# Attention phase: the weight waits and Vector prologue at the start, and the last two batches' second normalisation, LSTM operand preparation and PSUM banks at the end

A Trainium2 kernel in raw Bass, reviewed for correctness before it was run.

## The reference

~~~python
import numpy as np
import jax
import jax.numpy as jnp
def _softmax(x, axis=-1):
    return jax.nn.softmax(x, axis=axis)
def _gelu(x):
    return jax.nn.gelu(x, approximate=True)
def _silu(x):
    return jax.nn.silu(x)
def _sigmoid(x):
    return jax.nn.sigmoid(x)
def _layernorm(x, axis=-1, eps=1e-05):
    m = jnp.mean(x, axis=axis, keepdims=True)
    v = jnp.var(x, axis=axis, keepdims=True)
    return (x - m) / jnp.sqrt(v + eps)
def _scatter_add(tgt, idx, src, axis=0):
    return tgt.at[idx].add(src)
def _segment_sum(src, seg, n):
    return jax.ops.segment_sum(src, seg, n)
kernel_name = 'mk_adj_ffn_d2_adj_r2_1b211c'
def setup_inputs(seed: int=0):
    np.random.seed(seed)
    _w = jnp.asarray
    def _rec_inputs():
        import jax
        import jax.numpy as jnp
        _gk = jax.random.key(seed)
        x = 7.22e-05 + 1 * jax.random.normal(jax.random.fold_in(_gk, 1), (32, 256, 256), jnp.float32)
        _w = (1.0 + jnp.arange(256, dtype=jnp.float32)) ** (-0.5)
        _w = _w / _w.mean()
        _pij = jnp.clip(0.0625 * _w[:, None] * _w[None, :], 0.0, 1.0)
        _a = jax.random.uniform(jax.random.fold_in(_gk, 2), (32, 256, 256)) < _pij
        adj = _a.astype(jnp.int32)
        return (x, adj)
    x, adj = _rec_inputs()
    def _L0_gnn_setup():
        import jax, jax.numpy as jnp
        import numpy as np
        EMBED_DIM = 256
        N_HEADS = 8
        HEAD_DIM = EMBED_DIM // N_HEADS
        NEG_INF = -1000000000.0
        key = jax.random.key(seed)
        ks = jax.random.split(key, 10)
        bs, n_agents = (64, 128)
        inputs = jax.random.normal(ks[0], (bs, n_agents, EMBED_DIM), dtype=jnp.float32)
        adj = jax.random.randint(ks[1], (bs, n_agents, n_agents), 0, 2, dtype=jnp.int32)
        s = 1.0 / np.sqrt(EMBED_DIM)
        Wq = jax.random.normal(ks[2], (EMBED_DIM, EMBED_DIM), dtype=jnp.float32) * s
        Wk = jax.random.normal(ks[3], (EMBED_DIM, EMBED_DIM), dtype=jnp.float32) * s
        Wv = jax.random.normal(ks[4], (EMBED_DIM, EMBED_DIM), dtype=jnp.float32) * s
        Wo = jax.random.normal(ks[5], (EMBED_DIM, EMBED_DIM), dtype=jnp.float32) * s
        bq = jnp.zeros((EMBED_DIM,), jnp.float32)
        bk = jnp.zeros((EMBED_DIM,), jnp.float32)
        bv = jnp.zeros((EMBED_DIM,), jnp.float32)
        bo = jnp.zeros((EMBED_DIM,), jnp.float32)
        return {'inputs': inputs, 'adj': adj, 'Wq': Wq, 'bq': bq, 'Wk': Wk, 'bk': bk, 'Wv': Wv, 'bv': bv, 'Wo': Wo, 'bo': bo}
    _L0_gnn_all = _L0_gnn_setup()
    _L0_gnn_in = {k: v for k, v in _L0_gnn_all.items() if k in ('Wq', 'bq', 'Wk', 'bk', 'Wv', 'bv', 'Wo', 'bo')}
    del _L0_gnn_all
    def _L0_ffn_setup():
        import jax, jax.numpy as jnp
        import numpy as np
        INPUT_SIZE = 256
        HIDDEN_SIZE = 256
        key = jax.random.key(seed)
        ks = jax.random.split(key, 9)
        B, T, I, H = (64, 256, INPUT_SIZE, HIDDEN_SIZE)
        scale = 1.0 / np.sqrt(I + H)
        x = jax.random.normal(ks[0], (B, T, I), dtype=jnp.float32)
        def lin(kw, kb):
            W = jax.random.uniform(kw, (I + H, H), minval=-scale, maxval=scale, dtype=jnp.float32)
            b = jax.random.uniform(kb, (H,), minval=-scale, maxval=scale, dtype=jnp.float32)
            return (W, b)
        W_f, b_f = lin(ks[1], ks[2])
        W_i, b_i = lin(ks[3], ks[4])
        W_c, b_c = lin(ks[5], ks[6])
        W_o, b_o = lin(ks[7], ks[8])
        return {'x': x, 'W_f': W_f, 'b_f': b_f, 'W_i': W_i, 'b_i': b_i, 'W_c': W_c, 'b_c': b_c, 'W_o': W_o, 'b_o': b_o}
    _L0_ffn_all = _L0_ffn_setup()
    _L0_ffn_in = {k: v for k, v in _L0_ffn_all.items() if k in ('W_f', 'b_f', 'W_i', 'b_i', 'W_c', 'b_c', 'W_o', 'b_o')}
    del _L0_ffn_all
    def _L1_gnn_setup():
        import jax, jax.numpy as jnp
        import numpy as np
        L = 3
        D = 256
        B, N = (8, 512)
        EPS = 1e-05
        def layernorm(x, gamma, beta):
            mu = jnp.mean(x, axis=-1, keepdims=True)
            var = jnp.var(x, axis=-1, keepdims=True)
            return (x - mu) * jax.lax.rsqrt(var + EPS) * gamma + beta
        key = jax.random.key(seed)
        ks = jax.random.split(key, 12)
        s = 1.0 / np.sqrt(D)
        node_features = jax.random.normal(ks[0], (B, N, D), dtype=jnp.float32)
        adjacency_matrix = jax.random.randint(ks[1], (B, N, N), 0, 2, dtype=jnp.int32)
        return {'node_features': node_features, 'adjacency_matrix': adjacency_matrix, 'attn_w': jax.random.normal(ks[2], (L, 2 * D), dtype=jnp.float32) * (1.0 / np.sqrt(2 * D)), 'attn_b': jax.random.normal(ks[3], (L,), dtype=jnp.float32) * 0.01, 'W1': jax.random.normal(ks[4], (L, D, 4 * D), dtype=jnp.float32) * s, 'b1': jnp.zeros((L, 4 * D), dtype=jnp.float32), 'W2': jax.random.normal(ks[5], (L, 4 * D, D), dtype=jnp.float32) * (1.0 / np.sqrt(4 * D)), 'b2': jnp.zeros((L, D), dtype=jnp.float32), 'g1': jnp.ones((L, D), dtype=jnp.float32), 'beta1': jnp.zeros((L, D), dtype=jnp.float32), 'g2': jnp.ones((L, D), dtype=jnp.float32), 'beta2': jnp.zeros((L, D), dtype=jnp.float32)}
    _L1_gnn_all = _L1_gnn_setup()
    _L1_gnn_in = {k: v for k, v in _L1_gnn_all.items() if k in ('attn_w', 'attn_b', 'W1', 'b1', 'W2', 'b2', 'g1', 'beta1', 'g2', 'beta2')}
    del _L1_gnn_all
    def _L1_ffn_setup():
        import jax, jax.numpy as jnp
        import numpy as np
        FP8_MAX = 448.0
        K, N = (256, 256)
        key = jax.random.key(seed)
        kx, kw = jax.random.split(key)
        x = jax.random.normal(kx, (8, 4096, K), dtype=jnp.float32)
        weight = jax.random.normal(kw, (K, N), dtype=jnp.float32) * 0.02
        return {'x': x, 'weight': weight}
    _L1_ffn_all = _L1_ffn_setup()
    _L1_ffn_in = {k: v for k, v in _L1_ffn_all.items() if k in ('weight',)}
    del _L1_ffn_all
    return {'x': x, 'adj': adj, 'L0_gnn_Wq': _L0_gnn_in['Wq'], 'L0_gnn_bq': _L0_gnn_in['bq'], 'L0_gnn_Wk': _L0_gnn_in['Wk'], 'L0_gnn_bk': _L0_gnn_in['bk'], 'L0_gnn_Wv': _L0_gnn_in['Wv'], 'L0_gnn_bv': _L0_gnn_in['bv'], 'L0_gnn_Wo': _L0_gnn_in['Wo'], 'L0_gnn_bo': _L0_gnn_in['bo'], 'L0_ffn_W_f': _L0_ffn_in['W_f'], 'L0_ffn_b_f': _L0_ffn_in['b_f'], 'L0_ffn_W_i': _L0_ffn_in['W_i'], 'L0_ffn_b_i': _L0_ffn_in['b_i'], 'L0_ffn_W_c': _L0_ffn_in['W_c'], 'L0_ffn_b_c': _L0_ffn_in['b_c'], 'L0_ffn_W_o': _L0_ffn_in['W_o'], 'L0_ffn_b_o': _L0_ffn_in['b_o'], 'L1_gnn_attn_w': _L1_gnn_in['attn_w'], 'L1_gnn_attn_b': _L1_gnn_in['attn_b'], 'L1_gnn_W1': _L1_gnn_in['W1'], 'L1_gnn_b1': _L1_gnn_in['b1'], 'L1_gnn_W2': _L1_gnn_in['W2'], 'L1_gnn_b2': _L1_gnn_in['b2'], 'L1_gnn_g1': _L1_gnn_in['g1'], 'L1_gnn_beta1': _L1_gnn_in['beta1'], 'L1_gnn_g2': _L1_gnn_in['g2'], 'L1_gnn_beta2': _L1_gnn_in['beta2'], 'L1_ffn_weight': _L1_ffn_in['weight']}
def reference(x, adj, L0_gnn_Wq, L0_gnn_bq, L0_gnn_Wk, L0_gnn_bk, L0_gnn_Wv, L0_gnn_bv, L0_gnn_Wo, L0_gnn_bo, L0_ffn_W_f, L0_ffn_b_f, L0_ffn_W_i, L0_ffn_b_i, L0_ffn_W_c, L0_ffn_b_c, L0_ffn_W_o, L0_ffn_b_o, L1_gnn_attn_w, L1_gnn_attn_b, L1_gnn_W1, L1_gnn_b1, L1_gnn_W2, L1_gnn_b2, L1_gnn_g1, L1_gnn_beta1, L1_gnn_g2, L1_gnn_beta2, L1_ffn_weight):
    import jax
    import jax.numpy as jnp
    def _L0_gnn_ref(inputs, adj, Wq, bq, Wk, bk, Wv, bv, Wo, bo):
        import jax, jax.numpy as jnp
        import numpy as np
        EMBED_DIM = 256
        N_HEADS = 8
        HEAD_DIM = EMBED_DIM // N_HEADS
        NEG_INF = -1000000000.0
        bs, n, _ = inputs.shape
        q = (inputs @ Wq + bq).reshape(bs, n, N_HEADS, HEAD_DIM)
        k = (inputs @ Wk + bk).reshape(bs, n, N_HEADS, HEAD_DIM)
        v = (inputs @ Wv + bv).reshape(bs, n, N_HEADS, HEAD_DIM)
        logits = jnp.einsum('bqhd,bkhd->bhqk', q, k) / np.sqrt(HEAD_DIM)
        mask = (adj > 0)[:, None, :, :]
        logits = jnp.where(mask, logits, NEG_INF)
        attn = jax.nn.softmax(logits, axis=-1)
        out = jnp.einsum('bhqk,bkhd->bqhd', attn, v).reshape(bs, n, EMBED_DIM)
        out = out @ Wo + bo
        return jax.nn.relu(out)
    def _L0_ffn_ref(x, W_f, b_f, W_i, b_i, W_c, b_c, W_o, b_o):
        import jax, jax.numpy as jnp
        import numpy as np
        INPUT_SIZE = 256
        HIDDEN_SIZE = 256
        B, T, I = x.shape
        H = W_f.shape[1]
        h0 = jnp.zeros((B, H), dtype=x.dtype)
        c0 = jnp.zeros((B, H), dtype=x.dtype)
        def step(carry, x_t):
            h_prev, c_prev = carry
            combined = jnp.concatenate((x_t, h_prev), axis=1)
            f_t = jax.nn.sigmoid(combined @ W_f + b_f)
            i_t = jax.nn.sigmoid(combined @ W_i + b_i)
            c_tilde = jnp.tanh(combined @ W_c + b_c)
            c_t = f_t * c_prev + i_t * c_tilde
            o_t = jax.nn.sigmoid(combined @ W_o + b_o)
            h_t = o_t * jnp.tanh(c_t)
            return ((h_t, c_t), h_t)
        _, hs = jax.lax.scan(step, (h0, c0), jnp.swapaxes(x, 0, 1))
        return jnp.swapaxes(hs, 0, 1)
    def _L1_gnn_ref(node_features, adjacency_matrix, attn_w, attn_b, W1, b1, W2, b2, g1, beta1, g2, beta2):
        import jax, jax.numpy as jnp
        import numpy as np
        L = 3
        D = 256
        B, N = (8, 512)
        EPS = 1e-05
        def layernorm(x, gamma, beta):
            mu = jnp.mean(x, axis=-1, keepdims=True)
            var = jnp.var(x, axis=-1, keepdims=True)
            return (x - mu) * jax.lax.rsqrt(var + EPS) * gamma + beta
        n = adjacency_matrix.shape[-1]
        mask = adjacency_matrix.astype(jnp.float32) + jnp.eye(n, dtype=jnp.float32) > 0
        x = node_features
        d = x.shape[-1]
        for l in range(attn_w.shape[0]):
            si = x @ attn_w[l, :d]
            sj = x @ attn_w[l, d:]
            scores = si[:, :, None] + sj[:, None, :] + attn_b[l]
            scores = jnp.where(scores >= 0, scores, 0.2 * scores)
            scores = jnp.where(mask, scores, -jnp.inf)
            attn = jax.nn.softmax(scores, axis=-1)
            agg = jnp.einsum('bij,bjd->bid', attn, x)
            h = layernorm(x + agg, g1[l], beta1[l])
            ff = jax.nn.gelu(h @ W1[l] + b1[l], approximate=False) @ W2[l] + b2[l]
            x = layernorm(h + ff, g2[l], beta2[l])
        return x
    def _L1_ffn_ref(x, weight):
        import jax, jax.numpy as jnp
        import numpy as np
        FP8_MAX = 448.0
        K, N = (256, 256)
        B, S, _ = x.shape
        x2d = x.reshape(-1, K)
        x_amax = jnp.max(jnp.abs(x2d))
        x_scale = FP8_MAX / jnp.maximum(x_amax, 1e-12)
        x_fp8 = jnp.clip(x2d * x_scale, -FP8_MAX, FP8_MAX).astype(jnp.float8_e4m3fn)
        w_amax = jnp.max(jnp.abs(weight))
        w_scale = FP8_MAX / jnp.maximum(w_amax, 1e-12)
        w_fp8 = jnp.clip(weight.T * w_scale, -FP8_MAX, FP8_MAX).astype(jnp.float8_e4m3fn)
        res = jnp.matmul(x_fp8.astype(jnp.float32), w_fp8.astype(jnp.float32).T)
        out = res * (1.0 / x_scale * (1.0 / w_scale))
        return out.reshape(B, S, N).astype(x.dtype)
    x = x + _L0_gnn_ref(_layernorm(x, axis=-1), adj, L0_gnn_Wq, L0_gnn_bq, L0_gnn_Wk, L0_gnn_bk, L0_gnn_Wv, L0_gnn_bv, L0_gnn_Wo, L0_gnn_bo)
    x = x + _L0_ffn_ref(_layernorm(x, axis=-1), L0_ffn_W_f, L0_ffn_b_f, L0_ffn_W_i, L0_ffn_b_i, L0_ffn_W_c, L0_ffn_b_c, L0_ffn_W_o, L0_ffn_b_o)
    x = x + _L1_gnn_ref(_layernorm(x, axis=-1), adj, L1_gnn_attn_w, L1_gnn_attn_b, L1_gnn_W1, L1_gnn_b1, L1_gnn_W2, L1_gnn_b2, L1_gnn_g1, L1_gnn_beta1, L1_gnn_g2, L1_gnn_beta2)
    x = x + _L1_ffn_ref(_layernorm(x, axis=-1), L1_ffn_weight)
    return x
_drawn_inputs = setup_inputs
def setup_inputs(seed=0):
    import zlib
    import numpy as np
    out = dict(_drawn_inputs(seed))
    spreads = {'L0_gnn_bq': (0.0, 0.355),
     'L0_gnn_bk': (0.0, 2.0),
     'L0_gnn_bv': (0.0, 0.1),
     'L0_gnn_bo': (0.0, 0.1),
     'L1_gnn_b1': (0.0, 0.1),
     'L1_gnn_b2': (0.0, 0.1),
     'L1_gnn_g1': (1.0, 0.2),
     'L1_gnn_beta1': (0.0, 0.1),
     'L1_gnn_g2': (1.0, 0.2),
     'L1_gnn_beta2': (0.0, 0.1)}
    factors = {'L0_ffn_W_f': 5.04,
     'L0_ffn_b_f': 58.8,
     'L0_ffn_W_i': 3.014,
     'L0_ffn_b_i': 51.448,
     'L0_ffn_W_o': 3.03,
     'L0_ffn_b_o': 47.338,
     'L1_gnn_attn_b': 64.0}
    for name, (base, spread) in spreads.items():
        noise = np.random.default_rng([zlib.crc32(name.encode()), seed]).standard_normal(out[name].shape)
        drawn = base * np.exp(spread * noise) if base else spread * noise
        out[name] = jnp.asarray(drawn.astype(out[name].dtype))
    for name, factor in factors.items():
        out[name] = (out[name] * factor).astype(out[name].dtype)
    return out
~~~

## The kernel before

This version passed the check below.

Parts that the change does not touch are left out, as marked.

~~~python
from contextlib import ExitStack
import numpy as np
import concourse.bass as bass
from concourse import mybir
F32 = mybir.dt.float32
F32R = mybir.dt.float32r
BF16 = mybir.dt.bfloat16
I32 = mybir.dt.int32
ALU = mybir.AluOpType
ACT = mybir.ActivationFunctionType
AX = mybir.AxisListType
P = 128
B, N, D = 32, 256, 256
NT = N // P
KC = D // P
H, HD = 8, 32
HG = P // HD
L = 3
FF = 4 * D
MC = FF // P
EPS = 1e-5
MASKED = -1e30
GATES = 4
Q = 4
HQ = D // Q
SEG = 2
PROBS = 2
BIAS_AT = (0, 32, 64)
FP8_MAX = 448.0
def after(eng, sem, value):
    if isinstance(value, int) and value <= 0:
        return
    eng.wait_ge(sem, value)
def alone(eng, sem, value, passed):
    eng.wait_ge(sem, value)
    eng.sem_inc(passed, 1)
def constants(nc, t):
    with ExitStack() as ctx:
        cleared, made, picks_cleared = (t.keep.enter_context(nc.semaphore(n)) for n in ("cleared", "made", "picks_cleared"))
# ... lines 40 to 61 left out
def attention_phase(nc, t, a, masks_out):
    with ExitStack() as ctx:
        def sb(name, shape, dt=F32):
            return ctx.enter_context(nc.sbuf_tensor("a_" + name, shape, dt))
        def ps(name):
            return ctx.enter_context(nc.psum_tensor("a_" + name, [P, 512], F32))
        def sem(name):
            t.spent_sems.append(t.keep.enter_context(nc.semaphore("a_" + name)))
# ... lines 70 to 100 left out
        stats2_done, mv2_done, veps2_done, rstd2_done, xn2_done = (
            sem(n) for n in ("stats2_done", "mv2_done", "veps2_done", "rstd2_done", "xn2_done"))
        xnT_ps, xnT_done, xn2T_ps, xn2T_done = sem("xnT_ps"), sem("xnT_done"), sem("xn2T_ps"), sem("xn2T_done")
        xnT_rest_done, upper_done, split_done = sem("xnT_rest_done"), sem("upper_done"), sem("split_done")
        q_ps, k_ps, v_ps = sem("q_ps"), sem("k_ps"), sem("v_ps")
        q_done, k_done, v_done = sem("q_done"), sem("k_done"), sem("v_done")
        scores_ps, max_done, probs_done = sem("scores_ps"), sem("max_done"), sem("probs_done")
        turned_ps, early_done, late_done = sem("turned_ps"), sem("early_done"), sem("late_done")
        heads_ps, rden_done, heads_done = sem("heads_ps"), sem("rden_done"), sem("heads_done")
        tiny_done, spread_done = sem("tiny_done"), sem("spread_done")
        proj_ps, gated_done, x_done = sem("proj_ps"), sem("gated_done"), sem("x_done")
        passed, pool_passed = sem("passed"), sem("pool_passed")
        bias_done = sem("bias_done")
        def walk(eng, graph):
            for b in range(2):
# ... lines 116 to 121 left out
        def exists(b):
            return not isinstance(b, int) or 0 <= b < B
        with nc.Block() as block:
            @block.sync
            def _(sp):
                def load_x(b):
                    after(sp, x_in, b * 16)
                    sp.dma_start(t.x[:, b, :, :], a["x"][b].rearrange("(t p) d -> p t d", p=P)).then_inc(x_in, 16)
                def load_adj(b):
                    after(sp, gmask_done, b)
                    after(sp, mask_done, b)
                    sp.dma_start(adj[:, :, :], a["adj"][b].rearrange("(t p) d -> p t d", p=P)).then_inc(adj_in, 16)
                def store(b):
                    sp.wait_ge(gmask_done, b + 1)
                    sp.dma_start(masks_out[b], t.gmask[:, :]).then_inc(gmask_stored, 16)
                load_x(0)
                load_adj(0)
                for w, src in ((wq, a["L0_gnn_Wq"]), (wk, a["L0_gnn_Wk"]), (wv, a["L0_gnn_Wv"]), (wo, a["L0_gnn_Wo"])):
                    sp.dma_start(w[:, :, :], src.rearrange("(c p) n -> p c n", p=P)).then_inc(weights_in, 16)
                with nc.allow_non_contiguous_dma(reason="bias columns"):
                    sp.dma_start(bq_col[:, :], a["L0_gnn_bq"].rearrange("(c p) -> p c", p=P)).then_inc(rows_in, 16)
                    sp.dma_start(bk_col[:, :], a["L0_gnn_bk"].rearrange("(c p) -> p c", p=P)).then_inc(rows_in, 16)
                sp.dma_start(bv_row[:, :], a["L0_gnn_bv"].partition_broadcast(P)).then_inc(rows_in, 16)
                sp.dma_start(bo_row[:, :], a["L0_gnn_bo"].partition_broadcast(P)).then_inc(rows_in, 16)
                load_x(1)
                store(0)
                load_adj(1)
                load_x(2)
                load_lstm_weights(sp, t, a)
                with sp.Fori(1, B - 2) as b:
                    load_x(b + 2)
                    store(b)
                    load_adj(b + 1)
                store(B - 2)
# ... lines 156 to 159 left out
            def _(pool):
# ... lines 161 to 165 left out
                def norm1(b):
                    after(pool, xnT_ps, b)
                    alone(pool, rstd1_done, b + 1, pool_passed)
                    for it in range(NT):
                        last = pool.tensor_scalar(xn[:, it, :], t.x[:, b, it, :], mv1[:, it, 0:1], rstd1[:, it, :],
                                                  ALU.subtract, ALU.mult)
                    last.then_inc(xn_done, 1)
                def rsqrt2(b):
                    pool.wait_ge(mv2_done, b + 1)
                    pool.tensor_tensor(veps2[:, :, 0], mv2[:, :, 1], t.eps[:, :], ALU.add).then_inc(veps2_done, 1)
                    pool.wait_ge(veps2_done, b + 1)
                    pool.tensor_tensor(rstd2[:, :, 0], veps2[:, :, 0], t.power[:, :], ALU.pow).then_inc(rstd2_done, 1)
                def norm2(b):
                    pool.wait_ge(heads_ps, b + 2 if not isinstance(b, int) or b < B - 1 else B)
                    alone(pool, rstd2_done, b + 1, pool_passed)
                    for it in range(NT):
                        last = pool.tensor_scalar(xn2[:, it, :], t.x[:, b, it, :], mv2[:, it, 0:1], rstd2[:, it, :],
                                                  ALU.subtract, ALU.mult)
                    last.then_inc(xn2_done, 1)
                def spread_out(b):
                    pool.wait_ge(tiny_done, b + 1)
# ... lines 187 to 209 left out
                def graph(b, i):
# ... lines 211 to 214 left out
                    if exists(b - 2):
                        norm2(b - 2)
                    if exists(b + 1):
                        masks(b + 1, 1 - i)
# ... lines 219 to 224 left out
                def split_bias():
                    pool.wait_ge(t.lstm_weights_in, LSTM_IN)
                    pool.tensor_scalar(t.bias_rows[:, 0, :], t.bias_rows[:, 0, :], 0.5, None, ALU.mult)
                    pool.tensor_scalar(t.bias_rows[:, 2:4, :], t.bias_rows[:, 2:4, :], 0.5, None, ALU.mult).then_inc(bias_done, 1)
                    pool.wait_ge(bias_done, 1)
                    pool.tensor_copy(t.bias_parts[:, :, :], t.bias_rows[:, :, :]).then_inc(bias_done, 1)
                    pool.wait_ge(bias_done, 2)
                    pool.tensor_tensor(t.bias_rows[:, :, :], t.bias_rows[:, :, :], t.bias_parts[:, :, :],
                                       ALU.subtract).then_inc(bias_done, 1)
                    pool.wait_ge(bias_done, 3)
                    pool.tensor_copy(t.bias_second[:, :, :], t.bias_rows[:, :, :]).then_inc(bias_done, 1)
                    pool.wait_ge(bias_done, 4)
                    pool.tensor_copy(t.bias_parts[32:64, :, :], t.bias_second[32:64, :, :]).then_inc(bias_done, 1)
                    pool.wait_ge(bias_done, 5)
                    pool.tensor_tensor(t.bias_rows[:, :, :], t.bias_rows[:, :, :], t.bias_second[:, :, :],
                                       ALU.subtract).then_inc(bias_done, 1)
                    pool.wait_ge(bias_done, 6)
                    pool.tensor_copy(t.bias_parts[64:96, :, :], t.bias_rows[64:96, :, :])
                rsqrt1(0)
                norm1(0)
                masks(0, 0)
                pool.wait_ge(ident_done, 1)
                gmasks(0)
                rsqrt1(1)
                norm1(1)
                for b in range(B):
                    graph(b, b % 2)
                spread_out(B - 1)
                for b in range(B - 2, B):
                    rsqrt2(b)
                    norm2(b)
                split_bias()
            @block.scalar
            def _(act):
                def xnT_out(b):
                    act.wait_ge(xnT_ps, b + 1)
                    act.activation(xnT_upper[:, :, :], in_bank[:, :], ACT.Copy).then_inc(xnT_done, 1)
                def exponent(b, h):
                    act.wait_ge(max_done, b * H + h + 1)
                    after(act, turned_ps, b * H + h + 1 - PROBS)
                    for it in range(NT):
                        last = act.activation(probs[h % PROBS][:, it, :], score_bank[h % HG][:, it * N:(it + 1) * N],
                                              ACT.Exp, bias=nmax[:, h, it:it + 1], accum_out=den[:, h, it:it + 1])
                    last.then_inc(probs_done, 1)
                def late_out(b, h):
                    act.wait_ge(turned_ps, b * H + h + 1)
                    after(act, heads_ps, b)
                    act.activation(probsT[h][:, :, :], turn_bank[h % 2][:, :], ACT.Copy).then_inc(late_done, 1)
                def rden_out(b):
                    act.wait_ge(heads_ps, b + 1)
                    after(act, proj_ps, b)
                    act.activation(rden[:, :, :], in_bank[:, :], ACT.Copy).then_inc(rden_done, 1)
                def xn2T_out(b):
                    act.wait_ge(xn2T_ps, b + 1)
                    act.activation(t.seq[:, :, :, b], head_bank[:, :].rearrange("p (c n) -> p c n", c=KC),
                                   ACT.Copy).then_inc(xn2T_done, 1)
                def graph(b, i):
                    exponent(b, 0)
                    exponent(b, 1)
                    if exists(b - 1):
                        rden_out(b - 1)
                    exponent(b, 2)
                    exponent(b, 3)
                    late_out(b, 2)
                    if exists(b + 1):
                        xnT_out(b + 1)
                    if exists(b - 2):
                        xn2T_out(b - 2)
                    late_out(b, 3)
                    for h in range(HG, H):
                        exponent(b, h)
                    late_out(b, 6)
                    late_out(b, 7)
                xnT_out(0)
                walk(act, graph)
                rden_out(B - 1)
                for b in range(B - 2, B):
                    xn2T_out(b)
                act.wait_ge(t.lstm_weights_in, LSTM_IN)
                for w in (t.wx, t.wh):
                    act.activation(w[:, :, 0, :], w[:, :, 0, :], ACT.Copy, scale=0.5)
                    act.activation(w[:, :, 2:4, :], w[:, :, 2:4, :], ACT.Copy, scale=0.5)
            @block.vector
            def _(dve):
                def moments1(b):
                    after(dve, mv1_done, b)
                    alone(dve, x_in, b * 16 + 16, passed)
                    for it in range(NT):
                        last = dve.bn_stats(stats1[:, it, :], t.x[:, b, it, :])
                    last.then_inc(stats1_done, 1)
                    after(dve, xn_done, b)
                    alone(dve, stats1_done, b + 1, passed)
                    for it in range(NT):
                        last = dve.bn_aggr(mv1[:, it, :], stats1[:, it, :])
                    last.then_inc(mv1_done, 1)
                def xnT_rest_out(b):
                    dve.wait_ge(xnT_done, b + 1)
                    dve.tensor_tensor(xnT_rest[:, :, :], in_bank[:, :].rearrange("p (c n) -> p c n", c=KC),
                                      xnT_upper[:, :, :].bitcast(F32), ALU.subtract).then_inc(xnT_rest_done, 1)
                def q_out(b):
                    dve.wait_ge(q_ps, b + 1)
                    for c in range(KC):
                        last = dve.tensor_scalar(qT[:, c, :], in_bank[:, c * N:(c + 1) * N], qscale[:, :], bqs_col[:, c:c + 1],
                                                 ALU.mult, ALU.add)
                    last.then_inc(q_done, 1)
                def k_out(b):
                    dve.wait_ge(k_ps, b + 1)
                    for c in range(KC):
                        dve.tensor_scalar(kT[:, c, :], in_bank[:, c * N:(c + 1) * N], bk_col[:, c:c + 1], None,
                                          ALU.add).then_inc(k_done, 1)
                def v_out(b):
                    dve.wait_ge(v_ps, b + 1)
                    dve.tensor_tensor(v[:, :, :], in_bank[:, :].rearrange("p (t d) -> p t d", t=NT),
                                      bv_row[:, :].unsqueeze(1).broadcast_to((P, NT, D)), ALU.add).then_inc(v_done, 1)
                def largest(b, h):
# ... lines 340 to 342 left out
                def early_out(b, h):
                    dve.wait_ge(turned_ps, b * H + h + 1)
                    after(dve, heads_ps, b)
                    dve.tensor_copy(probsT[h][:, :, :], turn_bank[h % 2][:, :]).then_inc(early_done, 1)
                def reciprocals(b):
# ... lines 348 to 350 left out
                def heads_out(b):
                    dve.wait_ge(rden_done, b + 1)
                    dve.tensor_tensor(outT[:, :, :], head_bank[:, :].rearrange("p (c n) -> p c n", c=KC), rden[:, :, :],
                                      ALU.mult).then_inc(heads_done, 1)
                def gate(b):
                    dve.wait_ge(proj_ps, b + 1)
                    after(dve, xn2T_ps, b)
                    dve.tensor_tensor(gated[:, :, :], head_bank[:, :].rearrange("p (t d) -> p t d", t=NT),
                                      bo_row[:, :].unsqueeze(1).broadcast_to((P, NT, D)), ALU.add).then_inc(gated_done, 1)
                def residual(b):
                    dve.wait_ge(gated_done, b + 1)
                    dve.scalar_tensor_tensor(out=t.x[:, b, :, :], in0=gated[:, :, :], scalar=0.0, in1=t.x[:, b, :, :],
                                             op0=ALU.max, op1=ALU.add).then_inc(x_done, 1)
                def moments2(b):
                    alone(dve, x_done, b + 1, passed)
                    for it in range(NT):
                        last = dve.bn_stats(stats2[:, it, :], t.x[:, b, it, :])
                    last.then_inc(stats2_done, 1)
                    after(dve, xn2_done, b)
                    alone(dve, stats2_done, b + 1, passed)
                    for it in range(NT):
                        last = dve.bn_aggr(mv2[:, it, :], stats2[:, it, :])
                    last.then_inc(mv2_done, 1)
                def graph(b, i):
                    if exists(b - 1):
                        reciprocals(b - 1)
                    for h in range(HG):
                        largest(b, h)
                    early_out(b, 0)
                    if exists(b + 2):
                        moments1(b + 2)
                    if exists(b - 1):
                        heads_out(b - 1)
                    early_out(b, 1)
                    v_out(b)
                    if exists(b + 1):
                        xnT_rest_out(b + 1)
                    for h in range(HG, H):
                        largest(b, h)
                    if exists(b - 1):
                        gate(b - 1)
                    early_out(b, 4)
                    if exists(b + 1):
                        q_out(b + 1)
                    if exists(b - 1):
                        residual(b - 1)
                    early_out(b, 5)
                    if exists(b + 1):
                        k_out(b + 1)
                    if exists(b - 1):
                        moments2(b - 1)
                dve.tensor_copy(ident_int[:, :], t.ident[:, :]).then_inc(ident_done, 1)
                moments1(0)
                dve.wait_ge(rows_in, 4 * 16)
                dve.memset(qscale[:, :], HD ** -0.5)
                dve.tensor_scalar(bqs_col[:, :], bq_col[:, :], HD ** -0.5, None, ALU.mult).then_inc(bqs_done, 1)
                moments1(1)
                dve.wait_ge(weights_in, 4 * 16)
                for upper, w in zip(w_upper, (wq, wk, wv)):
                    last = dve.tensor_copy(upper[:, :, :], w[:, :, :])
                last.then_inc(upper_done, 1)
                dve.wait_ge(upper_done, 1)
                for rest, upper, w in zip(w_rest, w_upper, (wq, wk, wv)):
                    last = dve.tensor_tensor(rest[:, :, :], w[:, :, :], upper[:, :, :].bitcast(F32), ALU.subtract)
                last.then_inc(split_done, 1)
                xnT_rest_out(0)
                dve.wait_ge(bqs_done, 1)
                q_out(0)
                k_out(0)
                walk(dve, graph)
                reciprocals(B - 1)
                heads_out(B - 1)
                gate(B - 1)
                residual(B - 1)
                moments2(B - 1)
            @block.tensor
            def _(pe):
                def turn(bank, x):
                    for c in range(KC):
                        for it in range(NT):
                            last = pe.transpose(bank[:, c * N + it * P:c * N + (it + 1) * P], x[:, it, c * P:(c + 1) * P],
                                                t.ident[:, :])
                    return last
                def turn_xn(b):
                    pe.wait_ge(xn_done, b + 1)
                    after(pe, v_done, b)
                    turn(in_bank, xn).then_inc(xnT_ps, 1)
                def turn_xn2(b):
                    pe.wait_ge(xn2_done, b + 1)
                    if isinstance(b, int) and b == B - 1:
                        pe.wait_ge(gated_done, B)
                    else:
                        pe.wait_ge(heads_done, b + 2)
                    turn(head_bank, xn2).then_inc(xn2T_ps, 1)
                def multiply(out, w, x, first, last):
                    (w_up, w_low), (x_up, x_low) = w, x
                    pe.matmul(out, w_up, x_up, start=first, stop=False)
                    pe.matmul(out, w_up, x_low, start=False, stop=False)
                    return pe.matmul(out, w_low, x_up, start=False, stop=last)
                def project_in(which, m):
                    for c in range(KC):
                        last = multiply(in_bank[:, m * N:(m + 1) * N],
                                        [w[which][:, c, m * P:(m + 1) * P] for w in (w_upper, w_rest)],
                                        [xnT_upper[:, c, :], xnT_rest[:, c, :]], c == 0, c == KC - 1)
                    return last
                def queries(b):
                    pe.wait_ge(xnT_rest_done, b + 1)
# ... lines 458 to 465 left out
                def values(b):
                    if exists(b - 1):
                        pe.wait_ge(rden_done, b)
                    for it in range(NT):
                        for c in range(KC):
                            last = multiply(in_bank[:, it * D:(it + 1) * D],
                                            [x[:, c, it * P:(it + 1) * P] for x in (xnT_upper, xnT_rest)],
                                            [w[2][:, c, :] for w in (w_upper, w_rest)], c == 0, c == KC - 1)
# ... lines 474 to 478 left out
                def scores(b, g):
                    pe.wait_ge(k_done, b * KC + g + 1)
                    for it in range(NT):
                        for j in range(HG):
                            o = HD * j
                            last = pe.matmul(score_bank[j][:, it * N:(it + 1) * N], qT[o:o + HD, g, it * P:(it + 1) * P],
                                             kT[o:o + HD, g, :], start=False, stop=True, skip_group_check=True)
                            if it == NT - 1:
                                last.then_inc(scores_ps, 1)
                def turn_probs(b, h):
                    pe.wait_ge(probs_done, b * H + h + 1)
                    if h % HG < 2:
                        after(pe, late_done, b * (H // 2) + h // HG * 2 + h % 2 - 1)
                    else:
                        pe.wait_ge(early_done, b * (H // 2) + h // HG * 2 + h % 2 + 1)
                    for kt in range(NT):
# ... lines 495 to 498 left out
                def weigh(b):
# ... lines 500 to 503 left out
                    for g in range(KC):
                        for kt in range(NT):
                            for j in range(HG):
                                h = g * HG + j
                                pe.matmul(head_bank[j * HD:(j + 1) * HD, g * N:(g + 1) * N], v[:, kt, h * HD:(h + 1) * HD],
                                          probsT[h][:, kt, :], start=(kt == 0), stop=(kt == NT - 1), tile_position=(0, j * HD))
                    pe.wait_ge(spread_done, b + 1)
                    pe.wait_ge(k_done, (min(b + 2, B) if isinstance(b, int) else b + 2) * KC)
                    for g in range(KC):
                        for it in range(NT):
                            last = pe.transpose(in_bank[:, g * N + it * P:g * N + (it + 1) * P],
                                                spread[:, it, g * HG:(g + 1) * HG, :].rearrange("p j r -> p (j r)"), t.ident[:, :])
                    last.then_inc(heads_ps, 1)
                def project(b):
                    pe.wait_ge(heads_done, b + 1)
                    after(pe, xn2T_done, b)
                    for it in range(NT):
                        for c in range(KC):
                            last = pe.matmul(head_bank[:, it * D:(it + 1) * D], outT[:, c, it * P:(it + 1) * P],
                                             wo[:, c, :], start=(c == 0), stop=(c == KC - 1))
                    last.then_inc(proj_ps, 1)
                def graph(b, i):
                    scores(b, 0)
                    if exists(b - 1):
                        weigh(b - 1)
                    for h in range(2):
                        turn_probs(b, h)
                        cover(b, h + HG, i)
                    values(b)
                    turn_probs(b, 2)
                    cover(b, 2 + HG, i)
# ... lines 535 to 562 left out
def load_lstm_weights(eng, t, a):
    for g, name in enumerate(("i", "c", "f", "o")):
# ... lines 565 to 569 left out
        for k in BIAS_AT:
            eng.dma_start(t.bias_rows[k:k + Q, g, :], b.rearrange("(j d) -> j d", j=Q)).then_inc(t.lstm_weights_in, 16)
LSTM_IN = 16 * GATES * (1 + Q + len(BIAS_AT))
def lstm_phase(nc, t, a, hidden):
    with ExitStack() as ctx:
        def sb(name, shape, dt=F32):
            return ctx.enter_context(nc.sbuf_tensor("l_" + name, shape, dt))
        def sem(name):
            return t.whole.enter_context(nc.semaphore("l_" + name))
# ... lines 579 to 585 left out
        ic_bank, f_bank, o_bank = ([ctx.enter_context(nc.psum_tensor(f"l_{n}{i}", [P, 512], F32)) for i in range(2)]
# ... lines 587 to 592 left out
        STEPS = 2 * SEG
        with nc.Block() as block:
# ... lines 595 to 607 left out
            def _(pool):
                with pool.Fori(0, N // 2) as s:
                    for i in range(2):
                        pool.wait_ge(xt_free, s * 2 + i + 1)
                        pool.tensor_copy(xt[i][:, :, :], t.seq[:, :, s * 2 + i, :]).then_inc(xt_done, 1)
            @block.tensor
            def _(pe):
                def step(n, u):
                    parts = ((ic_bank[u % 2], slice(0, 2), ic_ps), (f_bank[u % 2], slice(2, 3), f_ps),
                             (o_bank[u % 2], slice(3, 4), o_ps))
                    def multiply(bank, gates, x, w, stop):
                        for c in range(KC):
                            for j in range(Q):
# ... lines 621 to 634 left out
                    for bank, gates, done in parts:
                        multiply(bank, gates, hT, wh, True).then_inc(done, 1)
                pe.sem_inc(xt_free, 2)
                with pe.Fori(0, N // STEPS) as s:
# ... lines 639 to 682 left out
def gnn_phase(nc, t, a, hidden, masks):
    with ExitStack() as ctx:
        def sb(name, shape, dt=F32):
            return ctx.enter_context(nc.sbuf_tensor("g_" + name, shape, dt))
        def ps(name):
            return ctx.enter_context(nc.psum_tensor("g_" + name, [P, 512], F32))
        def sem(name):
            return ctx.enter_context(nc.semaphore("g_" + name))
# ... lines 691 to 719 left out
        NB = MC // 2
        rows_in, cols_in, net_in, finish_in = sem("rows_in"), sem("cols_in"), sem("net_in"), sem("finish_in")
        ROWS_IN, COLS_IN, FINISH_IN = 3 * 16, 3 * 16, 2 * 16
# ... lines 723 to 757 left out
        with nc.Block() as block:
            @block.sync
            def _(sp):
                def load_hidden(e):
                    after(sp, extra_x, e)
                    sp.dma_start(hs[:, :, :], hidden[e].rearrange("(t p) d -> p t d", p=P)).then_inc(hs_in, 16)
                def row(name, l, dst, done):
                    sp.dma_start(dst[:, :], a[name][l].partition_broadcast(P)).then_inc(done, 16)
                load_hidden(0)
                sp.dma_start(aw_first[:, :, :], a["L1_gnn_attn_w"][0].rearrange("(s d) -> s d", s=2).partition_broadcast(P)
# ... lines 768 to 798 left out
            def _(pool):
# ... lines 800 to 813 left out
                def residual(l, b):
                    n = l * B + b
                    if isinstance(b, int) and b == 0:
                        pool.wait_ge(rows_in, (l + 1) * ROWS_IN)
                        pool.tensor_tensor(beta1_row[:, :], beta1_row[:, :], b2_row[:, :], ALU.add).then_inc(sums_done, 1)
                        pool.wait_ge(sums_done, l + 1)
# ... lines 820 to 884 left out
            def _(act):
# ... lines 886 to 900 left out
                def feed(l, b):
                    n = l * B + b
                    if isinstance(b, int) and b == 0:
                        act.wait_ge(bias_done, l + 1)
                    after(act, ff_ps, n)
                    for q in range(NB):
# ... lines 907 to 913 left out
                def norm1(l, b):
# ... lines 915 to 918 left out
                    last.then_inc(norm1_done, 1)
                def norm2(l, b):
                    n = l * B + b
                    act.wait_ge(nb2_done, n + 1)
# ... lines 923 to 967 left out
            def _(dve):
                def as_neighbour(l, b):
# ... lines 970 to 975 left out
                    after(dve, slopes_done, n)
                    dve.tensor_scalar(upper[:, :], pair[:, :, 1], 1.0, None, ALU.mult).then_inc(parts_done, 1)
                    dve.tensor_scalar(knee[:, :], pair[:, :, 0], ab_cols[:, l:l + 1], -0.8, ALU.add, ALU.mult)
                    dve.wait_ge(parts_done, 2 * n + 1)
                    dve.tensor_tensor(lower[:, :], pair[:, :, 1], upper[:, :].bitcast(F32), ALU.subtract).then_inc(parts_done, 1)
                def largest(l, b):
                    n = l * B + b
# ... lines 983 to 988 left out
                    dve.wait_ge(top_done, n + 1)
                    dve.tensor_scalar(shift[:, :], top[:, :], -1.0, None, ALU.mult).then_inc(shift_done, 1)
                def reciprocals(l, b):
                    n = l * B + b
# ... lines 993 to 1018 left out
                def split_hT(l, b):
                    n = l * B + b
                    dve.wait_ge(hT_upper_done, n + 1)
                    dve.tensor_tensor(hT_rest[:, :, :], turn_bank[:, :].rearrange("p (c n) -> p c n", c=KC),
                                      hT_upper[:, :, :].bitcast(F32), ALU.subtract).then_inc(hT_done, 1)
                def split_w1(l):
                    dve.wait_ge(w1_in, (l + 1) * 16)
# ... lines 1026 to 1035 left out
                def shift_bias(l):
                    dve.wait_ge(bias_ps, l + 1)
                    after(dve, gelu_done, l * B * NB)
                    dve.tensor_tensor(b1_shifted[:, :], agg_bank[:, 0:MC], b1_col[:, :], ALU.add).then_inc(bias_done, 1)
                def feed(l, b):
                    n = l * B + b
# ... lines 1042 to 1050 left out
                def moments2(l, b):
# ... lines 1052 to 1055 left out
                    last.then_inc(mv2_done, 1)
                def pairs(b, weights, done):
                    for s in range(2):
                        for it in range(NT):
                            last = dve.scalar_tensor_tensor(out=product[s][:, it, :], in0=t.nodes[:, b, it, :], scalar=1.0,
                                                            in1=weights[:, s, :], op0=ALU.mult, op1=ALU.mult,
                                                            accum_out=t.pair[:, b, it, s:s + 1])
                    last.then_inc(done, 1)
                def next_pair(l, b):
                    n = l * B + b
# ... lines 1066 to 1143 left out
            def _(pe):
# ... lines 1145 to 1167 left out
                def aggregate(l, b):
# ... lines 1169 to 1171 left out
                    if isinstance(b, int) and b == 1:
                        pe.wait_ge(bias_done, l + 1)
                    for it in range(NT):
                        for jt in range(NT):
# ... lines 1176 to 1248 left out
def last_phase(nc, t, a, out):
    STEP = float(2 ** 20)
    LEAST = 1.5 * 2 ** 14
    EXPONENT, HALF = 0x7F800000, 0x00400000
    U32 = mybir.dt.uint32
    with ExitStack() as ctx:
        def sb(name, shape, dt=F32):
            return ctx.enter_context(nc.sbuf_tensor("q_" + name, shape, dt))
        def sem(name):
            return ctx.enter_context(nc.semaphore("q_" + name))
# ... lines 1259 to 1267 left out
        turn_bank = [ctx.enter_context(nc.psum_tensor(f"q_T{i}", [P, 512], F32)) for i in range(2)]
        out_bank = [ctx.enter_context(nc.psum_tensor(f"q_O{i}", [P, 512], F32)) for i in range(2)]
# ... lines 1270 to 1275 left out
        G = B // 2
# ... lines 1277 to 1286 left out
        with nc.Block() as block:
# ... lines 1288 to 1320 left out
            def _(pe):
                def subtract(g, i):
                    pe.wait_ge(sum_done[i], g + 1)
                    pe.wait_ge(turned_done[i], g)
# ... lines 1325 to 1342 left out
            def _(dve):
# ... lines 1344 to 1359 left out
                dve.tensor_reduce(most[:, 1:2], weight[:, :, :], AX.XY, ALU.max, apply_absolute_value=True).then_inc(most_done, 1)
                dve.tensor_scalar(minus_ident[:, :], t.ident[:, :], -1.0, None, ALU.mult).then_inc(ident_done, 1)
                dve.wait_ge(tops_done, 1)
                dve.tensor_scalar(floor[:, :], tops[:, :], 1e-12, None, ALU.max).then_inc(math_done, 1)
                dve.wait_ge(math_done, 1)
                dve.reciprocal(inv[:, :], floor[:, :]).then_inc(math_done, 1)
                dve.wait_ge(math_done, 2)
                dve.tensor_scalar(scale[:, :], inv[:, :], FP8_MAX, None, ALU.mult).then_inc(math_done, 1)
                dve.wait_ge(math_done, 3)
                dve.reciprocal(rscale[:, :], scale[:, :]).then_inc(math_done, 1)
# ... lines 1370 to 1373 left out
                dve.wait_ge(wchain, 1)
                dve.tensor_scalar(weight[:, :, :], weight[:, :, :], -FP8_MAX, None, ALU.max).then_inc(wchain, 1)
                dve.wait_ge(wchain, 2)
                dve.tensor_scalar(wstep[:, :, :].bitcast(U32), weight[:, :, :].bitcast(U32), EXPONENT, HALF,
# ... lines 1378 to 1382 left out
                dve.wait_ge(wchain, 5)
                dve.tensor_tensor(wq[:, :, :], wsum[:, :, :], wstep[:, :, :], ALU.subtract).then_inc(wq_done, 1)
                with dve.Fori(0, G) as g:
                    for i in range(2):
# ... lines 1387 to 1389 left out
def build_program(nc, a, out):
    hidden = nc.dram_tensor("hidden", (B, N, D), F32, kind="Internal").ap()
    masks = nc.dram_tensor("masks", (B, P, NT * N), BF16, kind="Internal").ap()
    t = Shared()
    with ExitStack() as ctx:
        def sb(name, shape, dt=F32):
            return ctx.enter_context(nc.sbuf_tensor(name, shape, dt))
# ... lines 1397 to 1409 left out
        with ExitStack() as lstm:
            t.whole, t.keep, t.spent_sems = ctx, lstm, []
            constants(nc, t)
            t.wx, t.wh = (lstm.enter_context(nc.sbuf_tensor(n, [P, KC, GATES, D], F32)) for n in ("wx", "wh"))
            t.lstm_weights_in = ctx.enter_context(nc.semaphore("lstm_weights_in"))
            attention_phase(nc, t, a, masks)
            lstm_phase(nc, t, a, hidden)
        t.ffn_weight, t.ffn_weight_in = sb("ffn_weight", [P, KC, D]), ctx.enter_context(nc.semaphore("ffn_weight_in"))
        gnn_phase(nc, t, a, hidden, masks)
        last_phase(nc, t, a, out)
_INS = ['x', 'adj', 'L0_gnn_Wq', 'L0_gnn_bq', 'L0_gnn_Wk', 'L0_gnn_bk', 'L0_gnn_Wv', 'L0_gnn_bv', 'L0_gnn_Wo',
# ... lines 1421 to 1423 left out
def kernel(**inputs):
# ... lines 1425 to 1430 left out
    for name in _INS:
        x = _np.ascontiguousarray(inputs[name])
        arrays[f"in_{name}_dram"] = x
        args[name] = nc.dram_tensor(f"in_{name}_dram", x.shape, _mybir.dt.from_np(x.dtype), kind="ExternalInput").ap()
    out = nc.dram_tensor("out_0_dram", (B, N, D), F32, kind="ExternalOutput").ap()
# ... lines 1436 to 1439 left out
~~~

## The change

The edit shortens both ends of the attention phase. At the start, `wo` is counted on `rows_in`, so the Vector engine can split `wq`, `wk` and `wv` as soon as those three arrive, and the bias rows are awaited only before the query bias is needed. At the end, the LSTM bias and weight preparation on Pool and Scalar moves ahead of the final batch's dependent chain. The second normalisation of the last two batches runs on the Vector engine, and batch B-2 is transposed through the free `in_bank`, so that `project(B - 1)` need not wait for it to be copied out.

~~~diff
--- before.py
+++ after.py
@@ -135,10 +135,11 @@
                     sp.wait_ge(gmask_done, b + 1)
                     sp.dma_start(masks_out[b], t.gmask[:, :]).then_inc(gmask_stored, 16)
                 load_x(0)
                 load_adj(0)
-                for w, src in ((wq, a["L0_gnn_Wq"]), (wk, a["L0_gnn_Wk"]), (wv, a["L0_gnn_Wv"]), (wo, a["L0_gnn_Wo"])):
-                    sp.dma_start(w[:, :, :], src.rearrange("(c p) n -> p c n", p=P)).then_inc(weights_in, 16)
+                for w, src, done in ((wq, a["L0_gnn_Wq"], weights_in), (wk, a["L0_gnn_Wk"], weights_in),
+                                     (wv, a["L0_gnn_Wv"], weights_in), (wo, a["L0_gnn_Wo"], rows_in)):
+                    sp.dma_start(w[:, :, :], src.rearrange("(c p) n -> p c n", p=P)).then_inc(done, 16)
                 with nc.allow_non_contiguous_dma(reason="bias columns"):
                     sp.dma_start(bq_col[:, :], a["L0_gnn_bq"].rearrange("(c p) -> p c", p=P)).then_inc(rows_in, 16)
                     sp.dma_start(bk_col[:, :], a["L0_gnn_bk"].rearrange("(c p) -> p c", p=P)).then_inc(rows_in, 16)
                 sp.dma_start(bv_row[:, :], a["L0_gnn_bv"].partition_broadcast(P)).then_inc(rows_in, 16)
@@ -238,9 +239,10 @@
                     pool.wait_ge(bias_done, 5)
                     pool.tensor_tensor(t.bias_rows[:, :, :], t.bias_rows[:, :, :], t.bias_second[:, :, :],
                                        ALU.subtract).then_inc(bias_done, 1)
                     pool.wait_ge(bias_done, 6)
-                    pool.tensor_copy(t.bias_parts[64:96, :, :], t.bias_rows[64:96, :, :])
+                    pool.tensor_copy(t.bias_parts[64:96, :, :], t.bias_rows[64:96, :, :]).then_inc(bias_done, 1)
+                    pool.wait_ge(bias_done, 7)
                 rsqrt1(0)
                 norm1(0)
                 masks(0, 0)
                 pool.wait_ge(ident_done, 1)
@@ -248,13 +250,12 @@
                 rsqrt1(1)
                 norm1(1)
                 for b in range(B):
                     graph(b, b % 2)
+                split_bias()
                 spread_out(B - 1)
                 for b in range(B - 2, B):
                     rsqrt2(b)
-                    norm2(b)
-                split_bias()
             @block.scalar
             def _(act):
                 def xnT_out(b):
                     act.wait_ge(xnT_ps, b + 1)
@@ -275,9 +276,10 @@
                     after(act, proj_ps, b)
                     act.activation(rden[:, :, :], in_bank[:, :], ACT.Copy).then_inc(rden_done, 1)
                 def xn2T_out(b):
                     act.wait_ge(xn2T_ps, b + 1)
-                    act.activation(t.seq[:, :, :, b], head_bank[:, :].rearrange("p (c n) -> p c n", c=KC),
+                    bank = in_bank if isinstance(b, int) and b == B - 2 else head_bank
+                    act.activation(t.seq[:, :, :, b], bank[:, :].rearrange("p (c n) -> p c n", c=KC),
                                    ACT.Copy).then_inc(xn2T_done, 1)
                 def graph(b, i):
                     exponent(b, 0)
                     exponent(b, 1)
@@ -296,15 +298,15 @@
                     late_out(b, 6)
                     late_out(b, 7)
                 xnT_out(0)
                 walk(act, graph)
-                rden_out(B - 1)
-                for b in range(B - 2, B):
-                    xn2T_out(b)
                 act.wait_ge(t.lstm_weights_in, LSTM_IN)
                 for w in (t.wx, t.wh):
                     act.activation(w[:, :, 0, :], w[:, :, 0, :], ACT.Copy, scale=0.5)
                     act.activation(w[:, :, 2:4, :], w[:, :, 2:4, :], ACT.Copy, scale=0.5)
+                rden_out(B - 1)
+                for b in range(B - 2, B):
+                    xn2T_out(b)
             @block.vector
             def _(dve):
                 def moments1(b):
                     after(dve, mv1_done, b)
@@ -370,8 +372,15 @@
                     alone(dve, stats2_done, b + 1, passed)
                     for it in range(NT):
                         last = dve.bn_aggr(mv2[:, it, :], stats2[:, it, :])
                     last.then_inc(mv2_done, 1)
+                def norm2(b):
+                    dve.wait_ge(heads_ps, B)
+                    alone(dve, rstd2_done, b + 1, passed)
+                    for it in range(NT):
+                        last = dve.tensor_scalar(xn2[:, it, :], t.x[:, b, it, :], mv2[:, it, 0:1], rstd2[:, it, :],
+                                                 ALU.subtract, ALU.mult)
+                    last.then_inc(xn2_done, 1)
                 def graph(b, i):
                     if exists(b - 1):
                         reciprocals(b - 1)
                     for h in range(HG):
@@ -400,30 +409,32 @@
                     if exists(b - 1):
                         moments2(b - 1)
                 dve.tensor_copy(ident_int[:, :], t.ident[:, :]).then_inc(ident_done, 1)
                 moments1(0)
-                dve.wait_ge(rows_in, 4 * 16)
-                dve.memset(qscale[:, :], HD ** -0.5)
-                dve.tensor_scalar(bqs_col[:, :], bq_col[:, :], HD ** -0.5, None, ALU.mult).then_inc(bqs_done, 1)
-                moments1(1)
-                dve.wait_ge(weights_in, 4 * 16)
+                dve.wait_ge(weights_in, 3 * 16)
                 for upper, w in zip(w_upper, (wq, wk, wv)):
                     last = dve.tensor_copy(upper[:, :, :], w[:, :, :])
                 last.then_inc(upper_done, 1)
                 dve.wait_ge(upper_done, 1)
                 for rest, upper, w in zip(w_rest, w_upper, (wq, wk, wv)):
                     last = dve.tensor_tensor(rest[:, :, :], w[:, :, :], upper[:, :, :].bitcast(F32), ALU.subtract)
                 last.then_inc(split_done, 1)
                 xnT_rest_out(0)
+                dve.wait_ge(rows_in, 5 * 16)
+                dve.memset(qscale[:, :], HD ** -0.5)
+                dve.tensor_scalar(bqs_col[:, :], bq_col[:, :], HD ** -0.5, None, ALU.mult).then_inc(bqs_done, 1)
+                moments1(1)
                 dve.wait_ge(bqs_done, 1)
                 q_out(0)
                 k_out(0)
                 walk(dve, graph)
                 reciprocals(B - 1)
+                norm2(B - 2)
                 heads_out(B - 1)
                 gate(B - 1)
                 residual(B - 1)
                 moments2(B - 1)
+                norm2(B - 1)
             @block.tensor
             def _(pe):
                 def turn(bank, x):
                     for c in range(KC):
@@ -436,8 +447,12 @@
                     after(pe, v_done, b)
                     turn(in_bank, xn).then_inc(xnT_ps, 1)
                 def turn_xn2(b):
                     pe.wait_ge(xn2_done, b + 1)
+                    if isinstance(b, int) and b == B - 2:
+                        pe.wait_ge(rden_done, B)
+                        turn(in_bank, xn2).then_inc(xn2T_ps, 1)
+                        return
                     if isinstance(b, int) and b == B - 1:
                         pe.wait_ge(gated_done, B)
                     else:
                         pe.wait_ge(heads_done, b + 2)
@@ -515,9 +530,9 @@
                                                 spread[:, it, g * HG:(g + 1) * HG, :].rearrange("p j r -> p (j r)"), t.ident[:, :])
                     last.then_inc(heads_ps, 1)
                 def project(b):
                     pe.wait_ge(heads_done, b + 1)
-                    after(pe, xn2T_done, b)
+                    after(pe, xn2T_done, b if not isinstance(b, int) or b < B - 1 else B - 2)
                     for it in range(NT):
                         for c in range(KC):
                             last = pe.matmul(head_bank[:, it * D:(it + 1) * D], outT[:, c, it * P:(it + 1) * P],
                                              wo[:, c, :], start=(c == 0), stop=(c == KC - 1))
~~~

## The check

The check is the build for the chip, then a run in the instruction-level simulator with its race detector on. The run must end, and the outputs must be finite and agree with the reference within bounds. The ways it can end:

A. it passes
B. a data race: two accesses to the same memory (SBUF, PSUM or DRAM) that nothing orders, a PSUM bank conflict among them
C. a semaphore race: a wait that different increments can meet, or an increment or clear that is not ordered with a wait and can change what the wait sees
D. deadlock or hang: instructions wait on each other for ever, whether the build finds the cycle, the simulator stops, or the run times out
E. NaN or inf turns up in an output or on the way
F. wrong values: finite, but they differ from the reference by more than the check allows
G. a read of memory that was never written or still holds another tile's data, or an access out of bounds
H. the build refuses the kernel: no space, an operand or instruction that the hardware rules do not allow, or a check of the builder such as low-precision accumulation
I. the chip stops the program with an error

## The review, before the run

With B = 32, the tail batches are 30 and 31. The riskiest parts are the tail handshakes, because `xn2_done` now has two producers and `in_bank` has a new use.

**xn2_done.** Pool raises it to 30 with norm2(0..29) inside `graph`, and Vector adds 31 and 32. Before norm2(30), Vector ran moments2(30) in graph(31), with `after(dve, xn2_done, b)` at b = 30. All Pool increments are therefore seen before Vector adds its own. PE's wait for 30 (turn_xn2(29), in graph(31)) precedes weigh(31), and norm2(30) waits for `heads_ps` 32. That wait therefore cannot be met by Vector's increment.

**xn2 buffer.** norm2(30) overwrites what turn_xn2(29) read. `dve.wait_ge(heads_ps, B)` covers that through PE order. norm2(31) overwrites what turn_xn2(30) read, and `heads_ps` does not cover that. It is covered by gate(31), earlier on Vector, which holds `after(dve, xn2T_ps, b)` at 31.

**mv2 and rstd2.**
- moments2(31) rewrites `mv2` after `xn2_done` 31, so norm2(30) has finished. norm2(30) itself waited for `rstd2_done` 31, so rsqrt2(30) has read `mv2`.
- Pool's rsqrt2(31) rewrites `rstd2` only after `mv2_done` 32, which follows norm2(30)'s reads.
- norm2's pointer scalars are ordered by `rstd2_done`, which follows `mv2_done`.

**in_bank at the tail.**
- weigh(31) writes the denominators and raises `heads_ps`. `rden_out(31)` reads them and raises `rden_done` to 32.
- `turn_xn2(30)` waits for exactly that, and Scalar reads `in_bank` after `xn2T_ps` 31.
- The bank choice matches on both sides: an integer b equal to B - 2. Inside `graph` the argument reaches only B - 3, so those trips stay on `head_bank`.

**head_bank.** project(31) waits for `heads_done` 32 and `xn2T_done` 30. The reduced wait is right because batch 30 no longer uses this bank. turn_xn2(31) still waits for `gated_done` 32.

**Deadlock.**
- Vector reciprocals(31) leads to Pool spread_out(31), then PE weigh(31), then Scalar rden_out(31).
- norm2(30) needs weigh(31) and Pool rsqrt2(30), which needs `mv2_done` 31 from graph(31).
- turn_xn2(30) follows, then project(31), gate, moments2, rsqrt2(31), norm2(31) and turn_xn2(31). There is no cycle.
- PE's tail lines are not shown. The old `xn2T_done` 31 wait in project(31) forces turn_xn2(30) before project(31), and the old `heads_done` 32 wait forces weigh(31) before both.
- The earlier `lstm_weights_in` waits on Pool and Scalar depend only on DMAs issued before SP's loop: 16·4·8 = 512.

**Start.**
- `weights_in` gets 3·16 and `rows_in` gets 5·16, and each wait asks for the full total.
- `wo` reaches PE safely: Vector waits for `rows_in` 80, and project waits for a later `heads_done`.
- xnT_rest_out(0) needs only batch 0's chain, not moments1(1). Pool's rsqrt1(1) merely waits longer.
- `qscale` and `bqs_col` are still fenced by `bqs_done` before `q_out(0)`. `bk_col` and `bv_row` are used after the `rows_in` wait.

**LSTM operands.** `bias_parts`, `wx` and `wh` have no other user in this phase. The seventh `bias_done` increment is matched by its wait.

**Legality and numerics.** The new Vector `tensor_scalar` has two fp32 pointer scalars and the same formula as Pool's. The Trainium skill's Vector engine page requires only that the two share a dtype. The transposed layout is the same in either bank.

The least trusted place is unseen code: an omitted `weights_in` wait of 64 would hang. The visible PE uses get their weights through Vector's semaphores, and none waits on `weights_in` directly. Next comes the `xn2` reuse at batch 31, which rests on gate's wait.

Chances: A 90%, B 3%, C 2%, D 2.5%, E 0.3%, F 1%, G 0.4%, H 0.6%, I 0.2%.

Forecast: A

## The result

The version passed the check. It also gave the right result on a Trainium2 chip.

## An earlier try

An earlier version of this change failed with a data race:

~~~text
RaceCondition: Serialization hazard (Pool instruction with Q7 core 0 reading SBUF partitions 64-79 then Pool instruction with Q7 core 4 reading SBUF partitions 64-79): the earlier instruction is Pool instruction #525 and engine Pool is only synchronized with Pool instructions through #524 when the current instruction issues; two Q7 cores both reading, or both writing, the same 16 SBUF partitions at the same time can corrupt data and hang the Pool engine (seen on trn2 hardware). Make the Pool engine wait for the earlier instruction's completion before it issues the current one.
Earlier instruction:
I-1263 :  PL TensorCopy wait:S[a_bias_done]>=6 out=[dt.bfloat16@bias_parts_set+16384:[[256, 32], [1, 256]]] in=[dt.float32@bias_rows_set+16384:[[256, 32], [1, 256]]] 
Current instruction:
I-1266 :  PL TensorTensor wait:S[a_heads_ps]>=31 out=[dt.float32@a_xn2_set:[[512, 128], [1, 512]]] in=[dt.float32@a_tiny_rden_set:[[16, 128], [1, 2], [2, 8], [0, 32]], dt.float32@ones_r_set:[[1, 128], [0, 2], [0, 8], [0, 32]]] op=AluOpType.mult  update:S[a_spread_done]++1
~~~

From that version to this one:

~~~diff
--- before.py
+++ after.py
@@ -234,19 +234,20 @@
                                        ALU.subtract).then_inc(bias_done, 1)
                     pool.wait_ge(bias_done, 3)
                     pool.tensor_copy(t.bias_second[:, :, :], t.bias_rows[:, :, :]).then_inc(bias_done, 1)
                     pool.wait_ge(bias_done, 4)
                     pool.tensor_copy(t.bias_parts[32:64, :, :], t.bias_second[32:64, :, :]).then_inc(bias_done, 1)
                     pool.wait_ge(bias_done, 5)
                     pool.tensor_tensor(t.bias_rows[:, :, :], t.bias_rows[:, :, :], t.bias_second[:, :, :],
                                        ALU.subtract).then_inc(bias_done, 1)
                     pool.wait_ge(bias_done, 6)
-                    pool.tensor_copy(t.bias_parts[64:96, :, :], t.bias_rows[64:96, :, :])
+                    pool.tensor_copy(t.bias_parts[64:96, :, :], t.bias_rows[64:96, :, :]).then_inc(bias_done, 1)
+                    pool.wait_ge(bias_done, 7)
                 rsqrt1(0)
                 norm1(0)
                 masks(0, 0)
                 pool.wait_ge(ident_done, 1)
                 gmasks(0)
                 rsqrt1(1)
                 norm1(1)
                 for b in range(B):
                     graph(b, b % 2)
~~~

## Which parts matter

Each of these was run through the same check:

- the change without its part at lines 139 to 242 (from `for w, src in ((wq, a["L0_gnn_Wq"]), (wk, a["L0_gnn_Wk"]), (wv, a["L0_`) of the kernel before: failed with a semaphore race ("SemaphoreRace: DVE (I-1660) waits for semaphore $104 a_weights_in >= 48, which can be met by SP (I-89) (incremented it to 16), SP (I-90) (incremented it to 32), SP (I-91) (incremented it to 48) and also by SP (I-90) (incremented it to 32), SP (I-91) (incremented it to 48), SP (I-92) (incremented it to 64): on hardware the wait may pass after either.")
- the change without its part at lines 417 to 422 (from `dve.wait_ge(bqs_done, 1)`) of the kernel before: deadlocked ("DeadlockException: Deadlock detected! / simulate(): machine quiescent with 50 timeline(s) still parked — deadlock: /   core 0 I-1281: parked on DeviceAcquire { device: Engine { engine: Activation, component: WAIT_STAGE }, role: OTHER, parts: DeviceParts { mask: 65535, mode: 0 } }")

## Why

The pass and the correct chip result are given. Three places are settled by runs. The rest is read from the visible lines.

**Pool at the tail (earlier try decides).** `split_bias()` now stands before `spread_out(B - 1)`. Its last instruction copies only `[64:96]` of `t.bias_rows` into `t.bias_parts`. The next Pool instruction in the message is a full 128-partition TensorTensor.

The tool reports Q7 core 0, then core 4, both reading partitions 64-79. Pool was synchronised only through instruction #524, while the copy was #525. The Trainium skill's GPSIMD Engine Reference states the ground: consecutive Pool instructions are no barrier between Q7 cores.

In the kernel before, that copy was the last Pool call in the block, so it needed no increment there. Moved forward, it needs `.then_inc(bias_done, 1)` and `pool.wait_ge(bias_done, 7)`. Adding those two is the whole difference from the earlier try.

**Weights at the start (a run decides).** Vector waits `dve.wait_ge(weights_in, 3 * 16)`. That is sound only because `wo` now raises `rows_in`, which leaves three DMAs on `weights_in`. With the part at lines 139 to 242 left out, four DMAs raise it to 64. The tool then reported that 48 can be met by I-89, I-90, I-91 or by I-90, I-91, I-92.

The same move gives `rows_in` five DMAs, so `dve.wait_ge(rows_in, 5 * 16)` is a full total too. That left-out part also contained the `bias_done` edit. The race message concerns only `weights_in`.

**The moved prologue (a run decides).** Leaving out the part at lines 417 to 422 deadlocked. By the diff, its additions are the `rows_in` block through `moments1(1)`, and `norm2(B - 2)`. On Vector, `dve.wait_ge(bqs_done, 1)` comes after `xnT_rest_out(0)`. Without the part, no visible line raises `bqs_done`, so nothing shown can release that wait. The printed message names only an Activation instruction, so this is read from code. The missing `moments1(1)` and `norm2(B - 2)` would starve later waits as well.

**`xn2` and `spread`.** The earlier try's message gives `a_xn2_set` as the output of the instruction that raises `a_spread_done`, so `spread` and `xn2` share bytes.
- `dve.wait_ge(heads_ps, B)` in norm2 therefore does more than guard turn_xn2. `weigh(31)` transposes `spread` and then raises `heads_ps` to 32, so Vector overwrites it only afterwards.
- A target of 31 would let norm2(30) write before `weigh(31)` had finished reading `spread` (not run). The filling is earlier: Pool issues rsqrt2(30), whose `rstd2_done` norm2(30) awaits, after `spread_out(31)`.

**`mv2` and `rstd2`.** moments2(31) holds `after(dve, xn2_done, b)` at 31, so norm2(30) has finished before `mv2` is rewritten. Pool's rsqrt2(31) follows `mv2_done` 32, so `rstd2` is safe as well.

**Banks.** Batch 30 is transposed into `in_bank` after `pe.wait_ge(rden_done, B)`, and `xn2T_out` selects the same bank for b = 30. The last `head_bank` copy before project(31) is therefore batch 29's, and `xn2T_done` 30 covers it. Taking the lower count without the bank change would let project(31) overwrite batch 30 while Scalar reads it (not run).

**Not settled.** The tail bank and semaphore changes were not left out one at a time. PE's tail order and the bodies of `spread_out` and `reciprocals` are not printed.

## On a chip

The chip result was right, so nothing observed is left open, though one correct run does not by itself exclude a rare timing. The two orderings that matter most concern hardware behaviour: the Trainium skill's DMA page (DMA: Bandwidth & Descriptors) says completion is not FIFO per issuing engine, and the tool message says that such a Q7 overlap can corrupt data and hang the Pool engine, as seen on trn2 hardware.

## The review in hindsight

The forecast was right. The deciding steps were the tail trace through `xn2_done`, `in_bank` and `xn2T_done`, and the check that each start wait "asks for the full total".

There is one real gap. "The seventh `bias_done` increment is matched by its wait" treats that edit as bookkeeping and never asks why it is there. The visible code showed a `[64:96]` Pool copy that `split_bias()`'s new place puts directly ahead of `spread_out(B - 1)`. The earlier try shows that omitting the wait is a race.

The remark that "an omitted `weights_in` wait of 64 would hang" was a fair concern about unseen lines, and the pass rules it out. The review did not name the nearer danger, a wait of 48 with four DMAs on the semaphore, which a run shows to be a semaphore race. It did check the condition that prevents it.

The review explained `heads_ps` for `xn2` only through turn_xn2(29). That `spread` shares those bytes appears only in the tool message, and the buffer definitions are left out, so it is no fault of the reading.

## What to carry to other kernels

When a block of Pool work moves ahead of other Pool work, check each of its instructions that no completion wait has yet covered against the new successors: if two both read, or both write, overlapping SBUF partitions from different start partitions, put a completion wait or an explicit drain between them. When a wait on DMAs that are in flight together is lowered to a subset of them, move the remaining DMAs to another semaphore so that each wait on these DMAs asks for a full total. Raise the target on the semaphore that receives them, and check that every reader of the moved data is still ordered after its arrival.
